# A change to a kernel

A Trainium2 kernel in raw Bass. Each change is traced through the code before it is run; then its result is given, and at the end why.

## The inputs

From the reference program:

~~~python
kernel_name = 'mk_cond_seq_d1_seqx_r4_b6d1be'
_drawn_inputs = setup_inputs
def setup_inputs(seed: int=0):
    np.random.seed(seed)
    _w = jnp.asarray
    def _rec_inputs():
        import jax
        import jax.numpy as jnp
        _rk = jax.random.key(seed)
        x = -1.528e-05 + 0.9999 * jax.random.normal(jax.random.fold_in(_rk, 1), (64, 64, 512), jnp.float32)
        _lenS = 64 - jax.random.randint(jax.random.fold_in(_rk, 7), (64,), 0, max(1, 64 // 4) + 1, jnp.int32)
        _lenS2 = 64 - jax.random.randint(jax.random.fold_in(_rk, 8), (64,), 0, max(1, 64 // 4) + 1, jnp.int32)
        itok_B_1_2 = jax.random.randint(jax.random.fold_in(_rk, 11), (64,), 1, 3, jnp.int32)
        return (x, itok_B_1_2)
    x, itok_B_1_2 = _rec_inputs()
    def _L0_cond_setup():
        import jax, jax.numpy as jnp
        import numpy as np
        B, S, H = (8, 512, 512)
        BN = 256
        E = 3
        LN_EPS = 1e-05
        key = jax.random.key(seed)
        ks = jax.random.split(key, 8)
        stream = jax.random.randint(ks[0], (B,), 0, E, dtype=jnp.int32)
        hidden_states = jax.random.normal(ks[1], (B, S, H), dtype=jnp.float32)
        W_down = jax.random.normal(ks[2], (E, H, BN), dtype=jnp.float32) * 0.02
        b_down = jnp.zeros((E, BN), dtype=jnp.float32)
        W_up = jax.random.normal(ks[3], (E, BN, H), dtype=jnp.float32) * 0.02
        b_up = jnp.zeros((E, H), dtype=jnp.float32)
        ln_w = jnp.ones((E, H), dtype=jnp.float32)
        ln_b = jnp.zeros((E, H), dtype=jnp.float32)
        return {'stream': stream, 'hidden_states': hidden_states, 'W_down': W_down, 'b_down': b_down, 'W_up': W_up, 'b_up': b_up, 'ln_w': ln_w, 'ln_b': ln_b}
    _L0_cond_all = _L0_cond_setup()
    _L0_cond_in = {k: v for k, v in _L0_cond_all.items() if k in ('W_down', 'b_down', 'W_up', 'b_up', 'ln_w', 'ln_b')}
    del _L0_cond_all
    return {'x': x, 'itok_B_1_2': itok_B_1_2, 'L0_cond_W_down': _L0_cond_in['W_down'], 'L0_cond_b_down': _L0_cond_in['b_down'], 'L0_cond_W_up': _L0_cond_in['W_up'], 'L0_cond_b_up': _L0_cond_in['b_up'], 'L0_cond_ln_w': _L0_cond_in['ln_w'], 'L0_cond_ln_b': _L0_cond_in['ln_b']}
def setup_inputs(seed=0):
    import zlib
    import numpy as np
    out = dict(_drawn_inputs(seed))
    spreads = {'L0_cond_b_down': (0.0, 0.413),
     'L0_cond_b_up': (0.0, 0.1),
     'L0_cond_ln_w': (1.0, 0.2),
     'L0_cond_ln_b': (0.0, 0.1)}
    factors = {}
    for name, (base, spread) in spreads.items():
        noise = np.random.default_rng([zlib.crc32(name.encode()), seed]).standard_normal(out[name].shape)
        drawn = base * np.exp(spread * noise) if base else spread * noise
        out[name] = jnp.asarray(drawn.astype(out[name].dtype))
    for name, factor in factors.items():
        out[name] = (out[name] * factor).astype(out[name].dtype)
    return out
~~~

## The kernel

This version passes the check below.

~~~python
from contextlib import ExitStack
import numpy as np
import concourse.bass as bass
from concourse import mybir
P = 128
F32 = mybir.dt.float32
F32R = mybir.dt.float32r
I32 = mybir.dt.int32
ALU = mybir.AluOpType
ACT = mybir.ActivationFunctionType
SEQS, SEQ, H = 64, 64, 512
E, BN = 3, 256
EPS = 1e-5
PER_TILE = P // SEQ
TILES = SEQS // PER_TILE + (E - 1) // 2
SLOTS = TILES * PER_TILE
HC, BC = H // P, BN // P
RING = 4
DUMP = SEQS
OUT_SEQS = SEQS + E + 1
C_SLOT = 0
C_STEP = C_SLOT + SLOTS
C_BEFORE = C_STEP + E + 1
C_ONES = C_BEFORE + SEQS
C_SEQ = C_ONES + SEQS
C_DUMP = C_SEQ + 1
C_ALL = C_DUMP + SLOTS
T_LOAD = 0
T_STORE = SLOTS
T_OFF = 2 * SLOTS + 1
T_ALL = T_OFF + TILES + 2
def constants():
    c = np.zeros((SEQS, C_ALL), np.float32)
    c[:, C_SLOT:C_SLOT + SLOTS] = np.arange(SLOTS)
    c[:, C_STEP:C_STEP + E + 1] = [-1e30, *range(1, E), 1e30]
    c[:, C_BEFORE:C_BEFORE + SEQS] = np.triu(np.ones((SEQS, SEQS)), 1)
    c[:, C_ONES:C_ONES + SEQS] = 1
    c[:, C_SEQ] = np.arange(SEQS)
    c[:, C_DUMP:C_DUMP + SLOTS] = DUMP + E * (1 - np.arange(SLOTS) % 2)
    return c
def steps(eng, registers, step, first, last, loop):
    for t in range(first, RING * loop[0]):
        step(t, t % RING, t // RING, registers(t, 1), 0)
    with eng.Fori(loop[0], loop[1]) as r:
        regs = registers(r * RING, RING)
        for k in range(RING):
            step(r * RING + k, k, r, regs, k)
    for t in range(RING * loop[1], last + 1):
        step(t, t % RING, t // RING, registers(t, 1), 0)
def held(t, low=0, high=10**9):
    return not isinstance(t, int) or low <= t <= high
def build(nc, x, stream, w_down, b_down, w_up, b_up, ln_w, ln_b, const, identity, out):
    with ExitStack() as ctx:
        def sb(name, shape, dt=F32):
            return ctx.enter_context(nc.sbuf_tensor(name, shape, dt))
        def ps(name):
            return ctx.enter_context(nc.psum_tensor(name, [P, 512], F32))
        def sem(name):
            return ctx.enter_context(nc.semaphore(name))
        cst = sb("cst", [SEQS, C_ALL])
        ident = sb("ident", [P, P])
        wd_raw = sb("wd_raw", [P, E, HC, BN])
        wu_raw = sb("wu_raw", [P, E, BC, H])
        wd = sb("wd", [P, HC, E, 2 * BN], F32R)
        wu_hi = sb("wu_hi", [P, BC, E, H], F32R)
        wu_lo = sb("wu_lo", [P, BC, E, H], F32R)
        bd_all = sb("bd_all", [P, E, H])
        bu_all = sb("bu_all", [P, E * H])
        lnw_all = sb("lnw_all", [P, E * H])
        lnb_all = sb("lnb_all", [P, E * H])
        xs = [sb(f"x{k}", [P, H]) for k in range(RING)]
        xT_hi = [sb(f"xT_hi{k}", [P, H], F32R) for k in range(2)]
        xT_lo = [sb(f"xT_lo{k}", [P, H], F32R) for k in range(2)]
        xb = [sb(f"xb{k}", [P, H]) for k in range(RING)]
        g = [sb(f"g{k}", [P, BN]) for k in range(2)]
        gT_hi = [sb(f"gT_hi{k}", [P, BN], F32R) for k in range(2)]
        gT_lo = [sb(f"gT_lo{k}", [P, BN], F32R) for k in range(2)]
        ys = [sb(f"y{k}", [P, H]) for k in range(RING)]
        res = [sb(f"res{k}", [P, H]) for k in range(RING)]
        hb = [sb(f"hb{k}", [P, BN]) for k in range(2)]
        row_sum = [sb(f"row_sum{k}", [P, 1]) for k in range(RING)]
        minus_mean = [sb(f"minus_mean{k}", [P, 1]) for k in range(RING)]
        square = sb("square", [P, H])
        square_sum = [sb(f"square_sum{k}", [P, 1]) for k in range(RING)]
        warm = sb("warm", [P, 1])
        var_eps = [sb(f"var_eps{k}", [P, 1]) for k in range(RING)]
        rstd = [sb(f"rstd{k}", [P, 1]) for k in range(RING)]
        shift = [sb(f"shift{k}", [P, 1]) for k in range(RING)]
        minus_half = sb("minus_half", [P, 1])
        s_idx = sb("s_idx", [SEQS, 1], I32)
        s_wrap = sb("s_wrap", [SEQS, 1], I32)
        s_ge = sb("s_ge", [SEQS, E + 1])
        s_hot = sb("s_hot", [SEQS, E])
        s_up_i = sb("s_up_i", [SEQS, E], I32)
        s_pad_i = sb("s_pad_i", [SEQS, E], I32)
        s_prod = sb("s_prod", [SEQS, 2 * E])
        s_pos = sb("s_pos", [SEQS, 2])
        s_place = sb("s_place", [SEQS, SLOTS])
        s_row = sb("s_row", [1, 3, SLOTS])
        table = sb("table", [1, T_ALL], I32)
        xT_ps = [ps(f"xT_ps{k}") for k in range(2)]
        h_ps = [ps(f"h_ps{k}") for k in range(2)]
        gT_ps = [ps(f"gT_ps{k}") for k in range(2)]
        y_ps = [ps(f"y_ps{k}") for k in range(2)]
        rank_ps, slot_ps = h_ps[0], h_ps[1]
        stream_in = sem("stream_in")
        const_in = sem("const_in")
        ident_in = sem("ident_in")
        wd_in = [sem(f"wd_in{e}") for e in range(E)]
        wu_in = [sem(f"wu_in{e}") for e in range(E)]
        bd_in = sem("bd_in")
        bu_in = sem("bu_in")
        ln_in = sem("ln_in")
        x_in = [sem(f"x_in{k}") for k in range(RING)]
        stored = [sem(f"stored{k}") for k in range(RING)]
        sorting = sem("sorting")
        ranked = sem("ranked")
        loads_ready = sem("loads_ready")
        offsets_ready = sem("offsets_ready")
        stores_ready = sem("stores_ready")
        wd_hi_ready = sem("wd_hi_ready")
        wd_lo_ready = sem("wd_lo_ready")
        wu_hi_ready = sem("wu_hi_ready")
        wu_lo_ready = sem("wu_lo_ready")
        wu_lo_ready_pool = sem("wu_lo_ready_pool")
        wd_lo_ready_pool = sem("wd_lo_ready_pool")
        warmed = sem("warmed")
        half_ready = sem("half_ready")
        xT_ready = sem("xT_ready")
        xT_hi_ready = sem("xT_hi_ready")
        xT_lo_ready = sem("xT_lo_ready")
        h_ready = sem("h_ready")
        g_ready = sem("g_ready")
        gT_ready = sem("gT_ready")
        gT_hi_ready = sem("gT_hi_ready")
        gT_lo_ready = sem("gT_lo_ready")
        y_ready = sem("y_ready")
        xb_ready = sem("xb_ready")
        sum_ready = sem("sum_ready")
        hb_ready = sem("hb_ready")
        mean_ready = sem("mean_ready")
        squares_ready = sem("squares_ready")
        eps_added = sem("eps_added")
        rstd_ready = sem("rstd_ready")
        shift_ready = sem("shift_ready")
        norm_ready = sem("norm_ready")
        scaled = sem("scaled")
        scaled_dve = sem("scaled_dve")
        res_ready_dve = sem("res_ready_dve")
        res_ready = sem("res_ready")
        block = ctx.enter_context(nc.Block())
        def entries(eng, column, n, high):
            _, regs = nc.values_load_multi_w_load_instructions(
                table[0:1, bass.ds(column, n)], engines=[eng.engine], min_val=0, max_val=high,
                skip_runtime_bounds_check_because="the table's entries come from clamped experts and their ranks")
            return regs
        def offsets(eng, t, n):
            return entries(eng, t + T_OFF, n, (E - 1) * H)
        def to_all(w):
            return w.rearrange("(a e) n -> a (e n)", a=1).to_broadcast([P, w.shape[0] * w.shape[1]])
        def wait_result(eng, t):
            if isinstance(t, int) and t > LAST_POOL:
                eng.wait_ge(res_ready_dve, t - LAST_POOL)
            else:
                eng.wait_ge(res_ready, t + 1)
        LAST_POOL = TILES - 3
        LAG = 6
        def store(eng, k, s, seq):
            eng.dma_start(out[bass.ds(seq, 1)].rearrange("a s h -> (a s) h"),
                          res[k][s * SEQ:(s + 1) * SEQ, :]).then_inc(stored[k], 16)
        @block.sync
        def _(sp):
            sp.dma_start(s_idx[:], stream.rearrange("(b a) -> b a", a=1)).then_inc(stream_in, 16)
            for e in range(E):
                sp.dma_start(wd_raw[:, e],
                             w_down[e].rearrange("(c p) n -> p c n", p=P)).then_inc(wd_in[e], 16)
            sp.wait_ge(loads_ready, 1)
            def load(k, seqs):
                for s in range(PER_TILE):
                    sp.dma_start(xs[k][s * SEQ:(s + 1) * SEQ, :],
                                 x[bass.ds(seqs[s], 1)].rearrange("a s h -> (a s) h")).then_inc(x_in[k], 16)
            first = entries(sp, T_LOAD, RING * PER_TILE, SEQS - 1)
            load(0, first[0 * PER_TILE:])
            for e in range(E):
                sp.dma_start(wu_raw[:, e],
                             w_up[e].rearrange("(c p) n -> p c n", p=P)).then_inc(wu_in[e], 16)
            load(1, first[1 * PER_TILE:])
            sp.dma_start(bu_all[:], to_all(b_up)).then_inc(bu_in, 16)
            load(2, first[2 * PER_TILE:])
            sp.dma_start(lnw_all[:], to_all(ln_w)).then_inc(ln_in, 16)
            sp.dma_start(lnb_all[:], to_all(ln_b)).then_inc(ln_in, 16)
            load(3, first[3 * PER_TILE:])
            sp.wait_ge(stores_ready, 1)
            def registers(t, n):
                loads = stores = None
                if held(t, 0, TILES - 1 - RING):
                    loads = entries(sp, (t + RING) * PER_TILE + T_LOAD, n * PER_TILE, SEQS - 1)
                if held(t, LAG, TILES - 1 + LAG):
                    stores = entries(sp, t - LAG + T_STORE, n, OUT_SEQS - 1)
                return loads, stores
            def step(t, k, r, regs, i):
                loads, stores = regs
                if held(t, 0, TILES - 1 - RING):
                    sp.wait_ge(xT_ready, t + 1)
                    sp.wait_ge(xb_ready, t + 1)
                    load(k, loads[i * PER_TILE:])
                if held(t, LAG, TILES - 1 + LAG):
                    wait_result(sp, t - LAG)
                    store(sp, (k - LAG) % RING, 0, stores[i])
            steps(sp, registers, step, 0, TILES - 1 + LAG, (2, (TILES - RING) // RING))
            for k in range(RING):
                sp.wait_ge(stored[k], 16 * PER_TILE * len(range(k, TILES, RING)))
        @block.tensor
        def _(pe):
            pe.wait_ge(const_in, 16)
            pe.wait_ge(sorting, SORT_HOT)
            pe.matmul(rank_ps[0:SEQS, 0:E], cst[:, C_BEFORE:C_BEFORE + SEQS], s_hot[:],
                      start=True, stop=True)
            pe.matmul(rank_ps[0:SEQS, E:2 * E], cst[:, C_ONES:C_ONES + SEQS], s_hot[:],
                      start=True, stop=True).then_inc(ranked, 1)
            pe.wait_ge(sorting, SORT_PLACE)
            for row, values in enumerate(((cst[:, C_SEQ:C_SEQ + 1],), (s_ge[:, 1:2], s_ge[:, 2:3]),
                                          (cst[:, C_ONES:C_ONES + 1],))):
                for n, v in enumerate(values):
                    last = pe.matmul(slot_ps[0:1, row * SLOTS:(row + 1) * SLOTS], v, s_place[:],
                                     start=(n == 0), stop=(n == len(values) - 1))
            last.then_inc(ranked, 1)
            pe.wait_ge(ident_in, 16)
            def transpose_x(t, k, r):
                pe.wait_ge(x_in[k], (r + 1) * (16 * PER_TILE))
                if held(t, 2):
                    pe.wait_ge(xT_lo_ready, t - 1)
                for c in range(HC):
                    last = pe.transpose(xT_ps[k % 2][:, c * P:(c + 1) * P], xs[k][:, c * P:(c + 1) * P], ident[:])
                last.then_inc(xT_ready, 1)
            def wd_of(c, part, off):
                return wd[:, c].rearrange("p e n -> p (e n)")[:, bass.ds(off + part * BN, BN)]
            def wu_of(w, c, off):
                return w[:, c].rearrange("p e n -> p (e n)")[:, bass.ds(off, H)]
            def down(t, k, off):
                hi, lo, acc = xT_hi[k % 2], xT_lo[k % 2], h_ps[k % 2][:, 0:BN]
                pe.wait_ge(xT_hi_ready, t + 1)
                for c in range(HC):
                    pe.matmul(acc, hi[:, c * P:(c + 1) * P], wd_of(c, 0, off), start=(c == 0), stop=False)
                    pe.matmul(acc, hi[:, c * P:(c + 1) * P], wd_of(c, 1, off), start=False, stop=False)
                pe.wait_ge(xT_lo_ready, t + 1)
                for c in range(HC):
                    last = pe.matmul(acc, lo[:, c * P:(c + 1) * P], wd_of(c, 0, off), start=False,
                                     stop=(c == HC - 1))
                last.then_inc(h_ready, 1)
            def transpose_g(t, k):
                pe.wait_ge(g_ready, t + 1)
                for c in range(BC):
                    last = pe.transpose(gT_ps[k % 2][:, c * P:(c + 1) * P], g[k % 2][:, c * P:(c + 1) * P], ident[:])
                last.then_inc(gT_ready, 1)
            def up(t, k, off):
                hi, lo, acc = gT_hi[k % 2], gT_lo[k % 2], y_ps[k % 2][:]
                pe.wait_ge(gT_hi_ready, t + 1)
                if held(t, 2):
                    pe.wait_ge(sum_ready, t - 1)
                for c in range(BC):
                    pe.matmul(acc, hi[:, c * P:(c + 1) * P], wu_of(wu_hi, c, off), start=(c == 0), stop=False)
                    pe.matmul(acc, hi[:, c * P:(c + 1) * P], wu_of(wu_lo, c, off), start=False, stop=False)
                pe.wait_ge(gT_lo_ready, t + 1)
                for c in range(BC):
                    last = pe.matmul(acc, lo[:, c * P:(c + 1) * P], wu_of(wu_hi, c, off), start=False,
                                     stop=(c == BC - 1))
                last.then_inc(y_ready, 1)
            transpose_x(0, 0, 0)
            pe.wait_ge(wd_hi_ready, E)
            pe.wait_ge(wd_lo_ready, E - 1)
            pe.wait_ge(wd_lo_ready_pool, 1)
            pe.wait_ge(offsets_ready, 1)
            down(0, 0, offsets(pe, 0, 1)[0])
            def registers(t, n):
                return offsets(pe, t - 1, n + 2)
            def step(t, k, r, regs, i):
                if held(t, 0, TILES - 2):
                    transpose_x(t + 1, (k + 1) % RING, r + (k + 1) // RING)
                if held(t, 1):
                    if isinstance(t, int) and t == 1:
                        pe.wait_ge(wu_hi_ready, E)
                        pe.wait_ge(wu_lo_ready, E - 1)
                        pe.wait_ge(wu_lo_ready_pool, 1)
                    up(t - 1, (k - 1) % RING, regs[i])
                if held(t, 0, TILES - 1):
                    transpose_g(t, k)
                if held(t, 0, TILES - 2):
                    down(t + 1, (k + 1) % RING, regs[i + 2])
            steps(pe, registers, step, 0, TILES, (1, TILES // RING))
        @block.scalar
        def _(act):
            def high(dst, src):
                return act.activation(dst, src, ACT.Copy)
            act.dma_start(cst[:], const).then_inc(const_in, 16)
            act.dma_start(ident[:], identity).then_inc(ident_in, 16)
            act.wait_ge(half_ready, 1)
            act.activation(warm[:], minus_half[:], ACT.Gelu)
            for e in range(E):
                act.wait_ge(wd_in[e], 16)
                high(wd[:, :, e, 0:BN], wd_raw[:, e]).then_inc(wd_hi_ready, 1)
            act.dma_start(bd_all[:, :, 0:BN], to_all(b_down).rearrange("p (e n) -> p e n", e=E)).then_inc(bd_in, 16)
            def split_x(t, k):
                act.wait_ge(xT_ready, t + 1)
                if held(t, 2):
                    act.wait_ge(h_ready, t - 1)
                high(xT_hi[k % 2][:], xT_ps[k % 2][:]).then_inc(xT_hi_ready, 1)
            def gelu(t, k):
                act.wait_ge(hb_ready, t + 1)
                act.activation(g[k % 2][:], hb[k % 2][:], ACT.Gelu).then_inc(g_ready, 1)
            def split_g(t, k):
                act.wait_ge(gT_ready, t + 1)
                if held(t, 2):
                    act.wait_ge(y_ready, t - 1)
                high(gT_hi[k % 2][:], gT_ps[k % 2][:, 0:BN]).then_inc(gT_hi_ready, 1)
            def variance(t, k):
                act.wait_ge(mean_ready, t + 1)
                if held(t, RING):
                    act.wait_ge(rstd_ready, t - RING + 1)
                act.activation(square[:], ys[k][:], ACT.Square, bias=minus_mean[k][:],
                               accum_out=square_sum[k][:]).then_inc(squares_ready, 1)
                act.wait_ge(squares_ready, t + 1)
                act.activation(var_eps[k][:], square_sum[k][:], ACT.Copy, bias=EPS,
                               scale=1.0 / H).then_inc(eps_added, 1)
            def normalise(t, k, r):
                act.wait_ge(shift_ready, t + 1)
                if held(t, RING):
                    act.wait_ge(stored[k], r * (16 * PER_TILE))
                act.activation(res[k][:], ys[k][:], ACT.Identity, bias=shift[k][:],
                               scale=rstd[k][:]).then_inc(norm_ready, 1)
            split_x(0, 0)
            for e in range(E):
                act.wait_ge(wu_in[e], 16)
                high(wu_hi[:, :, e], wu_raw[:, e]).then_inc(wu_hi_ready, 1)
            def registers(t, n):
                if held(t, LAG, TILES - 1 + LAG):
                    return entries(act, t - LAG + T_STORE + TILES, n, OUT_SEQS - 1)
            def step(t, k, r, regs, i):
                if held(t, 0, TILES - 1):
                    gelu(t, k)
                if held(t, 0, TILES - 2):
                    split_x(t + 1, (k + 1) % RING)
                if held(t, 2, TILES + 1):
                    variance(t - 2, (k - 2) % RING)
                if held(t, 0, TILES - 1):
                    split_g(t, k)
                if held(t, 4, LAST_POOL + 4):
                    normalise(t - 4, (k - 4) % RING, r + (k - 4) // RING)
                if held(t, LAG, TILES - 1 + LAG):
                    wait_result(act, t - LAG)
                    store(act, (k - LAG) % RING, 1, regs[i])
            steps(act, registers, step, 0, TILES - 1 + LAG, (2, TILES // RING))
        @block.vector
        def _(dve):
            done = [0]
            def then(ins):
                done[0] += 1
                ins.then_inc(sorting, 1)
                dve.wait_ge(sorting, done[0])
            dve.memset(minus_half[:], -0.5).then_inc(half_ready, 1)
            then(dve.memset(table[:], 0))
            dve.wait_ge(stream_in, 16)
            then(dve.tensor_scalar(s_wrap[:], s_idx[:], 0.0, float(E), ALU.is_lt, ALU.mult))
            then(dve.tensor_tensor(s_wrap[:], s_idx[:], s_wrap[:], ALU.add))
            dve.wait_ge(const_in, 16)
            then(dve.tensor_scalar(s_ge[:], cst[:, C_STEP:C_STEP + E + 1], s_wrap[:], None, ALU.is_le))
            then(dve.tensor_tensor(s_hot[:], s_ge[:, 0:E], s_ge[:, 1:E + 1], ALU.subtract))
            assert done[0] == SORT_HOT
            dve.wait_ge(ranked, 1)
            then(dve.tensor_scalar(s_up_i[:], rank_ps[0:SEQS, E:2 * E], float(PER_TILE - 1), None, ALU.add))
            then(dve.tensor_scalar(s_pad_i[:], s_up_i[:], 1, 1, ALU.logical_shift_right, ALU.logical_shift_left))
            then(dve.scalar_tensor_tensor(out=s_prod[:, 0:E], in0=s_hot[:], scalar=1.0, in1=rank_ps[0:SEQS, 0:E],
                                          op0=ALU.mult, op1=ALU.mult, accum_out=s_pos[:, 0:1]))
            then(dve.scalar_tensor_tensor(out=s_prod[:, E:2 * E - 1], in0=s_pad_i[:, 0:E - 1], scalar=1.0,
                                          in1=s_ge[:, 1:E], op0=ALU.mult, op1=ALU.mult,
                                          accum_out=s_pos[:, 1:2]))
            then(dve.tensor_scalar(s_place[:], cst[:, C_SLOT:C_SLOT + SLOTS], s_pos[:, 0:1], s_pos[:, 1:2],
                                   ALU.subtract, ALU.is_equal))
            assert done[0] == SORT_PLACE
            dve.wait_ge(ranked, 2)
            seq, expert, taken = (slot_ps[0:1, j * SLOTS:(j + 1) * SLOTS] for j in range(3))
            first = expert.rearrange("a (t s) -> a t s", s=PER_TILE)[:, :, 0]
            dve.tensor_copy(table[0:1, T_LOAD:T_LOAD + SLOTS], seq).then_inc(loads_ready, 1)
            dve.tensor_scalar(table[0:1, T_OFF:T_OFF + TILES], first, float(H), None,
                              ALU.mult).then_inc(offsets_ready, 1)
            row1 = s_row[:, 1, :].rearrange("a (t s) -> a t s", s=PER_TILE)
            dump = cst[0:1, C_DUMP:C_DUMP + SLOTS].rearrange("a (t s) -> a t s", s=PER_TILE)
            for s in range(PER_TILE):
                dve.tensor_tensor(row1[:, :, s], dump[:, :, s], first, ALU.add)
            then(dve.tensor_scalar(s_row[:, 0, :], taken, -1.0, 1.0, ALU.mult, ALU.add))
            then(dve.tensor_tensor(s_row[:, 2, :], s_row[:, 1, :], s_row[:, 0, :], ALU.mult))
            dve.tensor_tensor(table[0:1, T_STORE:T_STORE + SLOTS].rearrange("a (s t) -> a t s", s=PER_TILE),
                              s_row[:, 2, :].rearrange("a (t s) -> a t s", s=PER_TILE),
                              seq.rearrange("a (t s) -> a t s", s=PER_TILE), ALU.add).then_inc(stores_ready, 1)
            def low(dst, whole, high):
                return dve.tensor_tensor(dst, whole, high, ALU.subtract)
            for e in range(1, E):
                dve.wait_ge(wd_hi_ready, e + 1)
                low(wd[:, :, e, BN:2 * BN], wd_raw[:, e], wd[:, :, e, 0:BN].bitcast(F32)).then_inc(wd_lo_ready, 1)
            def split_x(t, k):
                dve.wait_ge(xT_hi_ready, t + 1)
                low(xT_lo[k % 2][:], xT_ps[k % 2][:], xT_hi[k % 2][:].bitcast(F32)).then_inc(xT_lo_ready, 1)
            def split_g(t, k):
                dve.wait_ge(gT_hi_ready, t + 1)
                low(gT_lo[k % 2][:], gT_ps[k % 2][:, 0:BN], gT_hi[k % 2][:].bitcast(F32)).then_inc(gT_lo_ready, 1)
            def finish(t, k):
                off = offsets(dve, t, 1)[0]
                dve.wait_ge(ln_in, 32)
                dve.wait_ge(mean_ready, t + 1)
                dve.wait_ge(stored[k], 16 * PER_TILE * (t // RING))
                dve.scalar_tensor_tensor(out=res[k][:], in0=ys[k][:], scalar=minus_mean[k][:],
                                         in1=lnw_all[:, bass.ds(off, H)], op0=ALU.add,
                                         op1=ALU.mult).then_inc(scaled_dve, 1)
                dve.wait_ge(scaled_dve, t - LAST_POOL)
                dve.wait_ge(rstd_ready, t + 1)
                dve.scalar_tensor_tensor(out=res[k][:], in0=res[k][:], scalar=rstd[k][:],
                                         in1=lnb_all[:, bass.ds(off, H)], op0=ALU.mult,
                                         op1=ALU.add).then_inc(res_ready_dve, 1)
            def add_bias(t, k, r, off):
                dve.wait_ge(x_in[k], (r + 1) * (16 * PER_TILE))
                dve.tensor_tensor(xb[k][:], xs[k][:], bu_all[:, bass.ds(off, H)], ALU.add).then_inc(xb_ready, 1)
            def residual(t, k):
                dve.wait_ge(y_ready, t + 1)
                dve.wait_ge(xb_ready, t + 1)
                if held(t, RING):
                    dve.wait_ge(norm_ready, t - RING + 1)
                dve.scalar_tensor_tensor(out=ys[k][:], in0=y_ps[k % 2][:], scalar=1.0, in1=xb[k][:],
                                         op0=ALU.mult, op1=ALU.add, accum_out=row_sum[k][:]).then_inc(sum_ready, 1)
            def mean(t, k):
                dve.wait_ge(sum_ready, t + 1)
                dve.tensor_scalar(minus_mean[k][:], row_sum[k][:], -1.0 / H, None, ALU.mult).then_inc(mean_ready, 1)
            def shifts(t, k):
                dve.wait_ge(rstd_ready, t + 1)
                dve.tensor_scalar(shift[k][:], minus_mean[k][:], rstd[k][:], None, ALU.mult).then_inc(shift_ready, 1)
            def down_bias(t, k, off):
                dve.wait_ge(h_ready, t + 1)
                dve.tensor_tensor(hb[k % 2][:], h_ps[k % 2][:, 0:BN], bd_rows[:, bass.ds(off, BN)],
                                  ALU.add).then_inc(hb_ready, 1)
            bd_rows = bd_all[:].rearrange("p e n -> p (e n)")
            split_x(0, 0)
            for e in range(1, E):
                dve.wait_ge(wu_hi_ready, e + 1)
                low(wu_lo[:, :, e], wu_raw[:, e], wu_hi[:, :, e].bitcast(F32)).then_inc(wu_lo_ready, 1)
            dve.wait_ge(bd_in, 16)
            down_bias(0, 0, offsets(dve, 0, 1)[0])
            dve.wait_ge(bu_in, 16)
            add_bias(0, 0, 0, offsets(dve, 0, 1)[0])
            def registers(t, n):
                return offsets(dve, t, n + 1) if held(t, 0, TILES - 1) else None
            def step(t, k, r, regs, i):
                if held(t, 0, TILES - 2):
                    split_x(t + 1, (k + 1) % RING)
                if held(t, 1, TILES):
                    residual(t - 1, (k - 1) % RING)
                if held(t, 0, TILES - 1):
                    split_g(t, k)
                if held(t, 1, TILES):
                    mean(t - 1, (k - 1) % RING)
                if held(t, 0, TILES - 2):
                    down_bias(t + 1, (k + 1) % RING, regs[i + 1])
                if held(t, 0, TILES - 2):
                    add_bias(t + 1, (k + 1) % RING, r + (k + 1) // RING, regs[i + 1])
                if held(t, 3, LAST_POOL + 3):
                    shifts(t - 3, (k - 3) % RING)
                if isinstance(t, int) and t - 1 > LAST_POOL:
                    finish(t - 1, (k - 1) % RING)
            steps(dve, registers, step, 0, TILES, (2, TILES // RING))
        @block.gpsimd
        def _(pool):
            def low(dst, whole, high):
                return pool.tensor_tensor(dst, whole, high, ALU.subtract)
            pool.wait_ge(wd_hi_ready, 1)
            low(wd[:, :, 0, BN:2 * BN], wd_raw[:, 0], wd[:, :, 0, 0:BN].bitcast(F32)).then_inc(wd_lo_ready_pool, 1)
            pool.wait_ge(wu_hi_ready, 1)
            low(wu_lo[:, :, 0], wu_raw[:, 0], wu_hi[:, :, 0].bitcast(F32)).then_inc(wu_lo_ready_pool, 1)
            pool.wait_ge(half_ready, 1)
            pool.wait_ge(offsets_ready, 1)
            pool.wait_ge(ln_in, 32)
            def inverse_std(t, k):
                pool.wait_ge(eps_added, t + 1)
                if held(t, RING):
                    pool.wait_ge(norm_ready, t - RING + 1)
                pool.tensor_tensor(rstd[k][:], var_eps[k][:], minus_half[:], ALU.pow).then_inc(rstd_ready, 1)
            def scale(t, k, off):
                pool.wait_ge(norm_ready, t + 1)
                pool.tensor_tensor(res[k][:], res[k][:], lnw_all[:, bass.ds(off, H)], ALU.mult).then_inc(scaled, 1)
            def offset(t, k, off):
                pool.wait_ge(scaled, t + 1)
                pool.tensor_tensor(res[k][:], res[k][:], lnb_all[:, bass.ds(off, H)], ALU.add).then_inc(res_ready, 1)
            def registers(t, n):
                return offsets(pool, t - 2, n) if held(t, 2, LAST_POOL + 2) else None
            def step(t, k, r, regs, i):
                if held(t, 0, TILES - 1):
                    inverse_std(t, k)
                if held(t, 2, LAST_POOL + 2):
                    scale(t - 2, (k - 2) % RING, regs[i])
                    offset(t - 2, (k - 2) % RING, regs[i])
            steps(pool, registers, step, 0, TILES, (1, TILES // RING))
SORT_HOT, SORT_PLACE = 5, 10
_INS = ["x", "itok_B_1_2", "L0_cond_W_down", "L0_cond_b_down", "L0_cond_W_up", "L0_cond_b_up",
        "L0_cond_ln_w", "L0_cond_ln_b"]
def kernel(**inputs):
    import concourse.bacc as bacc
    from concourse.bass_utils import run_bass_kernel_spmd
    nc = bacc.Bacc("TRN2", target_bir_lowering=False, num_devices=1)
    arrays = {name: np.ascontiguousarray(inputs[name]) for name in _INS}
    arrays["constants"] = constants()
    arrays["identity"] = np.eye(P, dtype=np.float32)
    args = [nc.dram_tensor(name, a.shape, mybir.dt.from_np(a.dtype), kind="ExternalInput").ap()
            for name, a in arrays.items()]
    out = nc.dram_tensor("out", (OUT_SEQS, SEQ, H), F32, kind="ExternalOutput").ap()
    build(nc, *args, out)
    r = run_bass_kernel_spmd(nc, [arrays], core_ids=[0])
    return r.results[0]["out"][:SEQS]
~~~

## The check

Each version is built for the chip and then run in the instruction-level simulator with its race detector on. The run must end, and the outputs must be finite and agree with the reference within bounds. A version can fail by a data race, a semaphore race, a deadlock, NaN or inf, wrong values, a read of memory that it has not written, or a refusal by the build. The simulator fills memory that was never written with NaN and refuses most reads of bytes that still belong to an earlier tile.

## Change 1, to the kernel above

~~~diff
--- before.py
+++ after.py
@@ -163,7 +163,7 @@
                 eng.wait_ge(res_ready_dve, t - LAST_POOL)
             else:
                 eng.wait_ge(res_ready, t + 1)
-        LAST_POOL = TILES - 3
+        LAST_POOL = TILES - 5
         LAG = 6
         def store(eng, k, s, seq):
             eng.dma_start(out[bass.ds(seq, 1)].rearrange("a s h -> (a s) h"),
@@ -181,6 +181,7 @@
                                  x[bass.ds(seqs[s], 1)].rearrange("a s h -> (a s) h")).then_inc(x_in[k], 16)
             first = entries(sp, T_LOAD, RING * PER_TILE, SEQS - 1)
             load(0, first[0 * PER_TILE:])
+            sp.dma_start(bd_all[:, :, 0:BN], to_all(b_down).rearrange("p (e n) -> p e n", e=E)).then_inc(bd_in, 16)
             for e in range(E):
                 sp.dma_start(wu_raw[:, e],
                              w_up[e].rearrange("(c p) n -> p c n", p=P)).then_inc(wu_in[e], 16)
@@ -299,7 +300,6 @@
             for e in range(E):
                 act.wait_ge(wd_in[e], 16)
                 high(wd[:, :, e, 0:BN], wd_raw[:, e]).then_inc(wd_hi_ready, 1)
-            act.dma_start(bd_all[:, :, 0:BN], to_all(b_down).rearrange("p (e n) -> p e n", e=E)).then_inc(bd_in, 16)
             def split_x(t, k):
                 act.wait_ge(xT_ready, t + 1)
                 if held(t, 2):
@@ -330,13 +330,15 @@
                                scale=rstd[k][:]).then_inc(norm_ready, 1)
             split_x(0, 0)
             for e in range(E):
+                if e == E - 1:
+                    gelu(0, 0)
                 act.wait_ge(wu_in[e], 16)
                 high(wu_hi[:, :, e], wu_raw[:, e]).then_inc(wu_hi_ready, 1)
             def registers(t, n):
                 if held(t, LAG, TILES - 1 + LAG):
                     return entries(act, t - LAG + T_STORE + TILES, n, OUT_SEQS - 1)
             def step(t, k, r, regs, i):
-                if held(t, 0, TILES - 1):
+                if held(t, 1, TILES - 1):
                     gelu(t, k)
                 if held(t, 0, TILES - 2):
                     split_x(t + 1, (k + 1) % RING)
@@ -438,13 +440,11 @@
                                   ALU.add).then_inc(hb_ready, 1)
             bd_rows = bd_all[:].rearrange("p e n -> p (e n)")
             split_x(0, 0)
+            dve.wait_ge(bd_in, 16)
+            down_bias(0, 0, offsets(dve, 0, 1)[0])
             for e in range(1, E):
                 dve.wait_ge(wu_hi_ready, e + 1)
                 low(wu_lo[:, :, e], wu_raw[:, e], wu_hi[:, :, e].bitcast(F32)).then_inc(wu_lo_ready, 1)
-            dve.wait_ge(bd_in, 16)
-            down_bias(0, 0, offsets(dve, 0, 1)[0])
-            dve.wait_ge(bu_in, 16)
-            add_bias(0, 0, 0, offsets(dve, 0, 1)[0])
             def registers(t, n):
                 return offsets(dve, t, n + 1) if held(t, 0, TILES - 1) else None
             def step(t, k, r, regs, i):
@@ -458,13 +458,16 @@
                     mean(t - 1, (k - 1) % RING)
                 if held(t, 0, TILES - 2):
                     down_bias(t + 1, (k + 1) % RING, regs[i + 1])
+                if isinstance(t, int) and t == 0:
+                    dve.wait_ge(bu_in, 16)
+                    add_bias(0, 0, 0, regs[0])
                 if held(t, 0, TILES - 2):
                     add_bias(t + 1, (k + 1) % RING, r + (k + 1) // RING, regs[i + 1])
                 if held(t, 3, LAST_POOL + 3):
                     shifts(t - 3, (k - 3) % RING)
-                if isinstance(t, int) and t - 1 > LAST_POOL:
-                    finish(t - 1, (k - 1) % RING)
-            steps(dve, registers, step, 0, TILES, (2, TILES // RING))
+                if isinstance(t, int) and t - 2 > LAST_POOL:
+                    finish(t - 2, (k - 2) % RING)
+            steps(dve, registers, step, 0, TILES + 1, (2, TILES // RING))
         @block.gpsimd
         def _(pool):
             def low(dst, whole, high):
@@ -492,10 +495,14 @@
             def step(t, k, r, regs, i):
                 if held(t, 0, TILES - 1):
                     inverse_std(t, k)
-                if held(t, 2, LAST_POOL + 2):
+                if held(t, 2, LAST_POOL + 1):
                     scale(t - 2, (k - 2) % RING, regs[i])
                     offset(t - 2, (k - 2) % RING, regs[i])
-            steps(pool, registers, step, 0, TILES, (1, TILES // RING))
+                if isinstance(t, int) and t == LAST_POOL + 3:
+                    off = offsets(pool, LAST_POOL, 1)[0]
+                    scale(LAST_POOL, LAST_POOL % RING, off)
+                    offset(LAST_POOL, LAST_POOL % RING, off)
+            steps(pool, registers, step, 0, TILES, (1, (LAST_POOL + 2) // RING))
 SORT_HOT, SORT_PLACE = 5, 10
 _INS = ["x", "itok_B_1_2", "L0_cond_W_down", "L0_cond_b_down", "L0_cond_W_up", "L0_cond_b_up",
         "L0_cond_ln_w", "L0_cond_ln_b"]
~~~

### Trace

1. The hunks, in order.
 - `LAST_POOL` goes from `TILES - 3` to `TILES - 5`. This touches `wait_result`, `normalise`, `shifts`, `finish`, `scale` and `offset`.
 - The `bd_all` load moves from the ACT queue to the SP queue, after `load(0, ...)`. Semaphore `bd_in`.
 - On ACT, `gelu(0, 0)` moves ahead of the last `wu_hi` split, and the in-step gelu starts at t = 1.
 - On DVE, `down_bias(0, ...)` moves ahead of the `wu_lo` work. `add_bias(0, ...)` moves into step 0 with `regs[0]`.
 - On DVE, `finish` is called with t - 2, and the last step becomes `TILES + 1`.
 - On Pool, `scale`/`offset` in the step stop at `LAST_POOL + 1`, tile `LAST_POOL` is done at t = `LAST_POOL + 3`, and the loop ends at `(LAST_POOL + 2) // RING`.

2. Constants. `TILES = 64 // 2 + (3 - 1) // 2` = 33, `RING` = 4, so `LAST_POOL` was 30 and is now 28. Pool must finish tiles 0 to 28 and DVE tiles 29 to 32. `steps` runs Python integers up to `RING * loop[0] - 1`, then a runtime loop over r from `loop[0]` to `loop[1]` exclusive (the tail begins at `RING * loop[1]`), then integers to `last`.

3. The `bd_all` load. Is its first reader covered? `dve.wait_ge(bd_in, 16)` precedes `down_bias(0, ...)`, and the DMA is the only increment of `bd_in`. The load writes `[:, :, 0:BN]` of each expert, and the reader takes `bd_rows[:, bass.ds(off, BN)]` with off = e * 512, so exactly those columns. The bytes are covered.

4. Does the early `gelu(0, 0)` make a cycle? It waits `hb_ready` 1, from `down_bias(0)`. That waits `bd_in` and `h_ready` 1, from PE `down(0, ...)`, which needs `wd_hi_ready` 3, `wd_lo_ready` 2, `wd_lo_ready_pool` 1, `offsets_ready`, `xT_hi_ready` 1 and `xT_lo_ready` 1. ACT issues its wd splits and `split_x(0, 0)` before the gelu. DVE does its wd lows and `split_x(0, 0)` before `down_bias`. Pool's wd low comes first on Pool. None of these needs `wu_hi` of expert 2, so the chain is acyclic. `g[0]` is written once for tile 0, and `gelu` resumes at t = 1, so `g_ready` still counts one per tile.

5. `add_bias(0, 0, 0, regs[0])` at t = 0: `registers(0, 1)` returns offsets 0 and 1, so `regs[0]` is tile 0's offset. It runs before `add_bias(1, ...)`, keeping `xb_ready` in tile order. The earlier work in DVE step 0 (`split_x(1)`, `split_g(0)`, `down_bias(1)`) needs no `xb_ready`. SP waits for `xb_ready` only after the four initial loads are issued. `bu_in` is waited just before. No cycle there.

6. ACT's loop is (2, 8): integers 0 to 7, runtime t = 8 to 31, tail 32 to 38. `normalise` is held for 4 to 32: runtime trips give tiles 4 to 27 and t = 32 gives tile 28. So `norm_ready` reaches 29. The runtime stores on ACT reach tile 31 - 6 = 25, still Pool's, so `wait_result`'s dynamic branch on `res_ready` is right.

7. Pool's loop is (1, 7): integers 0 to 3, runtime t = 4 to 27, tail 28 to 33. Runtime scales cover tiles 2 to 25; t = 28 and 29 give 26 and 27; t = 30 gives none; t = 31 equals `LAST_POOL + 3` and gives tile 28. Every tile 0 to 28 appears once, in order. At t = 31 `inverse_std(31)` waits `eps_added` 32, then scale waits `norm_ready` 29 from ACT t = 32; both come from ACT steps that need no `scale(28)`. Pool is consistent.

8. DVE's loop is (2, 8): integers 0 to 7, runtime t = 8 to 31, tail `range(32, 35)`, that is 32, 33, 34. The call is `if isinstance(t, int) and t - 2 > LAST_POOL`, so t must be at least 31. Does t = 31 occur as an integer? It is r = 7, k = 3 of the runtime loop, where t is `r * RING + k`, a runtime expression, so the condition is false there. The tail makes `finish(30, 2)`, `finish(31, 3)` and `finish(32, 0)`. `finish(29, 1)` is never emitted. In the older version the test was t - 1 > 30, first true at t = 32, the first tail step, so no tile was lost; here the first tile falls inside the loop.

9. What follows for tile 29? ACT does not normalise it (step 6) and Pool does not scale it (step 7), so nothing writes its `res[1]`. The stores for it wait `res_ready_dve` at 29 - 28 = 1.

10. DVE at t = 32. `residual(31)` waits `y_ready` 32, `xb_ready` 32 and `norm_ready` 28, all attainable; `split_g(32)` and `mean(31)` follow. Then `finish(30, 2)` waits `ln_in` 32, `mean_ready` 31, and `stored[2]` at 32 * 7, met by the stores of tiles 2 to 26. Its first operation then does `.then_inc(scaled_dve, 1)`, the first increment ever, giving 1. Next comes `dve.wait_ge(scaled_dve, t - LAST_POOL)` = 30 - 28 = 2.

11. Can anything else raise `scaled_dve`? The only increment is in `finish`, and the next one lies on this same engine behind the wait. The value stays 1 and DVE stops. Since `residual(32)` is at t = 33, `sum_ready` 33 and `mean_ready` 33 never come, so ACT stops at `variance(32)` at t = 34. SP stops waiting for `res_ready_dve` 1 on tile 29, as no `res_ready_dve` increment has happened.

12. Could a race be met earlier? `rstd[k]` reuse waits `norm_ready` t - 3, and tile 32 waits 29, which is normalise of tile 28. `minus_mean[0]` for tile 32 follows `residual(32)`, which waits the same 29, while `shifts(28)` ran on DVE at t = 31. `res` writers keep their `stored[k]` waits. No unordered pair shows in the changed lines.

13. Weighing: the moved bias and gelu close. The missing `finish(29, 1)` makes `finish(30, 2)` wait for 2 on a semaphore that can only hold 1, on every schedule and for any input. The run should stall near its end, before any wrong output can be compared.

Verdict before the run: it deadlocks (chance of passing: 3 in 100).

### Result

The version deadlocked.

~~~text
DeadlockException: Deadlock detected!
simulate(): machine quiescent with 5 timeline(s) still parked — deadlock:
  Core 0: DVE waits for an instruction of its own.
  The program has branches, so an instruction said to be still to come may never run.
  Core 0: DVE is stuck at I-2240 (EventSemaphore, just before kernel.py:418): scaled_dve (Sem152) is 1 and must be >= 2. DVE I-2256 (TensorScalarPtr, kernel.py:413) would add 1, but comes 9 instructions after this wait, on the same engine; 1 more instruction would add to it.
  Core 0: PE is stuck at I-2480 (EventSemaphore, just after kernel.py:267): barrier_Pool_Activation_PE_DVE_SP_release (Sem97) is 0 and must be >= 1. PL I-2487 (EventSemaphore) would add 4, but comes 5 instructions after I-2470, where PL is stuck.
  Core 0: ACT is stuck at I-1766 (EventSemaphore, just before kernel.py:320): mean_ready (Sem145) is 32 and must be >= 33. DVE I-2249 (TensorScalarPtr, kernel.py:433) would add 1, but comes 5 instructions after I-2240, where DVE is stuck.
  Core 0: SP is stuck at I-2537 (FusedRegOps, just before kernel.py:169): res_ready_dve (Sem153) is 0 and must be >= 1. DVE I-2241 (TensorScalarPtr, kernel.py:418) would add 1, but comes 2 instructions after I-2240, where DVE is stuck; 2 more instructions would add to it.
  Core 0: PL is stuck at I-2470 (EventSemaphore, just before kernel.py:486): eps_added (Sem147) is 32 and must be >= 33. ACT I-1769 (Activation, kernel.py:323) would add 1, but comes 2 instructions after I-1766, where ACT is stuck.
~~~

## Trying a fix

Step 8 of the trace names the fault, and the message confirms it: `finish(29, 1)` is missing, so `scaled_dve` is 1 where `finish(30, 2)` needs 2. DVE's runtime loop must end by `(LAST_POOL + 3) // RING` = 7, making t = 31 an integer and keeping the new `finish` lag.

~~~diff
--- before.py
+++ after.py
@@ -468,5 +468,5 @@
                 if isinstance(t, int) and t - 2 > LAST_POOL:
                     finish(t - 2, (k - 2) % RING)
-            steps(dve, registers, step, 0, TILES + 1, (2, TILES // RING))
+            steps(dve, registers, step, 0, TILES + 1, (2, (LAST_POOL + 3) // RING))
         @block.gpsimd
         def _(pool):
~~~

Runtime trips now cover t = 8 to 27 and integers 28 to 34, so tiles 29 to 32 are finished and `scaled_dve` rises 1 to 4 as its waits ask. The new risk is `finish(29, 1)` blocking DVE at t = 31: its `rstd_ready` 30 needs `variance(29)`, which needs only `mean_ready` 30 from t = 30. `stored[1]` 224 needs tile 25, scaled at Pool t = 27. The later finishes close likewise; a hidden race is the remaining doubt. Chance of passing: 92 in 100.

The patched version passed the check.

The pass confirms in the simulator that DVE now finishes tile 29; the patched version was not run on a chip. The patch cures the fault and gives up no part of the change, only one trip of DVE's runtime loop, unrolled as t = 28 to 31. In the forecast, "needs only `mean_ready` 30" is false: `variance(29)` also waits for `rstd_ready` 26. The moved hunks were not tested alone.

## Why change 1 failed

A Python guard on `isinstance(t, int)` emits its call only in the unrolled steps, and `steps` passes an expression inside the runtime loop. Every tile left to `finish` must therefore fall in the tail. Before the change the first such step was t = 32, exactly where the tail began.

By the code a chip would hang too: the wait needs an increment that its own engine issues later. Not run.

The trace in hindsight. The forecast before the run was right. Step 8 decided it, by finding that t = 31 falls inside the runtime loop; steps 10 and 11 hold as well and give the stall as the message does. Pool's stall, not named in the trace, follows from ACT's. The deadlock left open whether the moved `bd_all` load and the early gelu are sound; the patched version changes only DVE's loop bound, so its pass supports steps 3 to 5 in the simulator.

To carry over. When a tile boundary constant, a step offset or a loop bound moves and a guard uses `isinstance(t, int)`, check that the first guarded t still falls in the unrolled part, here at or after `RING * loop[1]`, and not inside the runtime loop.
